# A change to a kernel

A Trainium2 kernel in Tile. Each change is traced through the code before it is run; then its result is given, and at the end why.

## The inputs

The reference program's inputs, by name, type and shape:

~~~text
L0_attn_x: float32 [2, 512, 512]
L0_attn_Wq: float32 [4096, 512]
L0_attn_Wk: float32 [1024, 512]
L0_attn_Wv: float32 [1024, 512]
L0_attn_Wo: float32 [512, 4096]
L0_attn_q_norm_w: float32 [128]
L0_attn_k_norm_w: float32 [128]
L0_ffn_gate_w: int32 [1376, 512]
L0_ffn_gate_s: float32 [1376]
L0_ffn_up_w: int32 [1376, 512]
L0_ffn_up_s: float32 [1376]
L0_ffn_down_w: int32 [512, 1376]
L0_ffn_down_s: float32 [512]
~~~

## The kernel

This version passes the check below. Parts that the changes do not touch are left out, as marked.

~~~python
import math
from contextlib import ExitStack
import concourse.bass as bass
import concourse.tile as tile
from concourse import mybir
from concourse.bass import ts
from concourse.masks import make_identity
from concourse._compat import with_exitstack
F32 = mybir.dt.float32
I32 = mybir.dt.int32
AF = mybir.ActivationFunctionType
ALU = mybir.AluOpType
AX = mybir.AxisListType
ENG = mybir.EngineType
P = 128
B, S, DM = 2, 512, 512
H, HKV, HD = 32, 8, 128
G = H // HKV
DFF = 1376
T = B * S
NT = T // P
NTB = S // P
NK = DM // P
NF = -(-DFF // P)
FL = DFF - (NF - 1) * P
KF = (NF - 1) // 2
Q = 32
NQ = P // Q
W3 = 3 * HD
WO = DM // 2
NTH = S // 2
H2 = P // 2
RMS_EPS = 1e-6
LN_EPS = 1e-5
NEG_INF = -1e30
MAX_INIT = 3e38
EARLY = 4
_START = 2 ** (-(2 ** (-(math.log2(H) - 3))))
SLOPES = [_START * _START**i for i in range(H)]
def pe(n):
    return max(0.14, n / 600)
TR = 0.107
def act(n, scaled=False):
    return 0.15 + 0.00084 * n + (0.1 if scaled else 0.0)
def dve(n):
    return 0.15 + 0.00106 * n
def pool_tt(n):
    return 0.27 + 0.00197 * n
def pool_ts(n):
    return 0.27 + 0.00083 * n
LAG = {"PE": 0.22, "DVE": 0.1, "ACT": 0.12, "POOL": 0.2, "SP": 0.1, "ACTQ": 0.1, "NONE": 0.0}
TABLE = 1.28
class Ring:
    def __init__(self, name, bufs, shape, dtype=F32, gate=None):
        self.name, self.bufs, self.shape, self.dtype = name, bufs, shape, dtype
        self.gate = gate
        self.pool = None
        self.slots = [None] * bufs
    def room(self):
        best = None
        for k, b in enumerate(self.slots):
            t = 0.0
            for u in b.users if b else ():
                if u["end"] is None:
                    break
                t = max(t, u["end"] + LAG[u["eng"]])
            else:
                if best is None or t < best[0]:
                    best = (t, k)
        return best
    def take(self, b):
        k = self.room()[1]
        self.slots[k] = b
        b.tile = self.pool.tile(self.shape, self.dtype, tag=f"{self.name}{k}", name=b.name, bufs=1)
class Buf:
    def __init__(self, ring, name):
        self.ring, self.name = ring, name
        self.users = []
        self.tile = None
    def __getitem__(self, i):
        return self.tile[i]
class Work:
    def __init__(self):
        self.ops = []
        self.wrote, self.read = {}, {}
    def add(self, costs, prio, fn, reads=(), writes=(), after=(), table=None, lag=0.0, port=False):
        op = {
            "costs": costs,
            "prio": prio,
            "fn": fn,
            "deps": set(id(o) for o in after),
            "obj": list(after),
            "takes": [],
            "end": None,
            "table": table,
            "lag": lag,
            "port": port,
            "n": len(self.ops),
        }
        deps = {id(o): o for o in after}
        for key in reads:
            o = self.wrote.get(key)
            assert o is not None, (key[0].name, key[1])
            deps[id(o)] = o
        for key in writes:
            o = self.wrote.get(key)
            if o is not None:
                deps[id(o)] = o
            for o in self.read.get(key, ()):
                deps[id(o)] = o
        for key in reads:
            if key not in writes:
                self.read.setdefault(key, []).append(op)
        for key in writes:
            self.wrote[key] = op
            self.read[key] = []
        bufs = []
        for key in list(reads) + list(writes):
            b = key[0]
            if b not in bufs:
                bufs.append(b)
        for b in bufs:
            op["takes"].append(b)
            b.users.append(op)
        op["deps"] = list(deps.values())
        self.ops.append(op)
        return op
    def emit(self):
        ops = self.ops
        left = [len(o["deps"]) for o in ops]
# ... lines 131 to 136 left out
        ready = []
        def at(o):
            t = 0.0
            for d in o["deps"]:
                t = max(t, d["end"] + d["lag"])
            return t
# ... lines 143 to 214 left out
def post_ln_block(
# ... lines 216 to 229 left out
    dwt: bass.AP,
    ds: bass.AP,
    out: bass.AP,
):
    nc = tc.nc
    PSUM = bass.MemoryType.PSUM
# ... lines 236 to 238 left out
    W = Work()
    vec = {"DVE": nc.vector, "POOL": nc.gpsimd}
    stages = {k: ctx.enter_context(ExitStack()) for k in ("all", "qkv", "att", "up", "down")}
    def open_pool(stage, name, bufs=1, side="left", space=None, **kw):
        if space is not None:
            kw["space"] = space
        return stages[stage].enter_context(tc.tile_pool(name=name, bufs=bufs, side=side, **kw))
    rings = {}
    def ring(stage, name, bufs, shape, dtype=F32, gate=None):
        r = Ring(name, bufs, shape, dtype, gate)
        rings.setdefault(stage, []).append(r)
        return r
    def fixed(ring_, name):
        return Buf(ring_, name)
    r_f = ring("psum", "f", 3, [P, S])
    r_sc = ring("psum", "sc", 2, [P, S])
    r_pt = ring("psum", "pt", 2, [P, S])
    r_po = ring("psum", "po", 1, [P, S])
    r_y = ring("all", "y", 1, [P, NT, DM])
    r_xT = ring("all", "xT", 2, [P, NK, S])
    r_sx = ring("all", "sx", 2, [P, 4, 2, S // 2])
    r_gs = ring("all", "gs", 1, [P, NF])
    r_us = ring("all", "us", 1, [P, NF])
    r_ds = ring("all", "ds", 1, [P, DM])
    r_qw = ring("all", "qw", 1, [P, 1])
    r_kw = ring("all", "kw", 1, [P, 1])
    r_id = ring("all", "ident", 1, [P, P])
    r_nh = ring("all", "nhalf", 1, [P, 2 * (G + 1)])
    r_ms = ring("all", "ms", 3, [P, 2, G + 1])
    r_inv = ring("all", "inv", 3, [P, 2, G + 1])
    r_nmax = ring("all", "nmax", 3, [P, NQ])
    r_den = ring("all", "den", 3, [P, NQ])
    r_rden = ring("all", "rden", 3, [P, NQ])
    r_stats = ring("all", "stats", 3, [P, 2, 6])
    r_mv = ring("all", "mv", 3, [P, 2])
    r_ve = ring("all", "ve", 3, [P, 1])
    r_rstd = ring("all", "rstd", 3, [P, 1])
    r_w = ring("qkv", "w", 2, [P, NK, 2, W3])
    r_tq = ring("qkv", "tq", 1, [P, 4, 2, W3])
    r_c = ring("qkv", "c", 2, [P, 2, 2, W3])
    r_sq = ring("qkv", "sq", 2, [P, 2, G + 1, HD])
    r_wo = ring("att", "wo", 2, [P, G, DM])
    r_to = ring("att", "to", 1, [P, 4, 2, WO])
    r_kT = ring("att", "kT", 2, [P, S])
    r_v = ring("att", "v", 2, [P, NTB, HD])
    r_qT = ring("att", "qT", 6, [P, NQ, G, Q])
    r_bias = ring("att", "bias", 2, [P, S])
    r_prT = ring("att", "prT", 5, [P, S])
    r_aT = ring("att", "aT", 3, [P, 2, G, P])
    r_so = ring("att", "so", 1, [P, 4, 2, P])
    r_rel = ring("att", "rel", 1, [P, S])
    r_vs = ring("att", "vs", 3, [P, HD])
    r_pr = [ring("att", f"pr{i}", 1, [P, NQ, (i + 1) * P]) for i in range(NTB)]
    for stage, side in (("all", "left"), ("qkv", "left"), ("att", "right")):
        for r in rings[stage]:
            r.pool = open_pool(stage, f"p_{r.name}", r.bufs, side)
    for r in rings["psum"]:
        r.pool = open_pool("all", f"p_{r.name}", r.bufs, space=PSUM)
    y = fixed(r_y, "y")
    gs_sb, us_sb, ds_sb = fixed(r_gs, "gs_sb"), fixed(r_us, "us_sb"), fixed(r_ds, "ds_sb")
    qw, kw = fixed(r_qw, "qw"), fixed(r_kw, "kw")
    ident, nhalf, rel = fixed(r_id, "ident"), fixed(r_nh, "nhalf"), fixed(r_rel, "rel")
    xT = [Buf(r_xT, f"xT_{b}") for b in range(B)]
    sx = [Buf(r_sx, f"sx_{b}") for b in range(B)]
    pr_of = [Buf(r_pr[i], f"pr{i}") for i in range(NTB)]
    A = lambda buf: (buf, 0)
    units = [(g, b, i) for g in range(HKV - 2) for b in range(B) for i in range(NTB)]
    units += [(g, b, i) for b in range(B) for g in (HKV - 2, HKV - 1) for i in range(NTB)]
    pairs = units[::2]
    NP = len(pairs)
    NU = len(units)
    first_pair = {}
    for p, (g, b, i) in enumerate(pairs):
        first_pair.setdefault(g, p)
    def load(mb, prio, fn, writes, reads=(), queue="SP", after=()):
        engine = {"SP": nc.sync, "ACTQ": nc.scalar}[queue]
        W.add({queue: mb / 0.3}, prio, lambda e: fn(engine), reads, writes, after)
    w_qkv, w_o = {}, {}
    def load_qkv(g, prio):
        w = Buf(r_w, f"w_{g}")
        w_qkv[g] = w
        src = wqt[:, ts(g, G * HD)].rearrange("(kc p) (n c) -> p kc n c", p=P, n=2)
        for kc in range(NK):
            at = prio + 0.01 * kc
            def queries(ns, kc=kc, at=at, queue="SP"):
                load(
                    0.13 * len(ns),
                    at,
                    lambda q: q.dma_start(
                        w[:, kc, ns[0] : ns[-1] + 1, : 2 * HD], src[:, kc, ns[0] : ns[-1] + 1]
                    ),
                    [(w, ("q", n, kc)) for n in ns],
                    queue=queue,
                )
            def other(n, kc=kc, at=at, queue="ACTQ"):
                load(
                    0.066,
                    at + 0.001,
                    lambda q: q.dma_start(
                        w[:, kc, n, 2 * HD :], (wkt, wvt)[n][ts(kc, P), ts(g, HD)]
                    ),
                    [(w, ("kv", n, kc))],
                    queue=queue,
                )
# ... lines 343 to 365 left out
    def load_x(b, kc, q, prio, queue="SP", parts=1):
        n = NTH // parts
        for k in range(parts):
# ... lines 369 to 377 left out
            )
    def x_keys(b, kcs, blocks):
        return [(xT[b], (kc, m)) for kc in kcs for m in blocks]
    def w_keys(g, kcs, ns=(0, 1)):
        w = w_qkv[g]
        return [(w, (k, n, kc)) for k in ("q", "kv") for kc in kcs for n in ns]
    def load_o(g, prio):
        wo = Buf(r_wo, f"wo_{g}")
        w_o[g] = wo
        load(
            1.05,
            prio,
            lambda q: q.dma_start(wo.tile, wot[ts(g, G * HD), :].rearrange("(h p) c -> p h c", p=P)),
            [A(wo)],
        )
    def start(e):
        make_identity(nc, ident.tile)
        nc.gpsimd.memset(nhalf.tile, -0.5)
    W.add({"POOL": 0.7}, -9.0, start, (), [A(ident), A(nhalf)])
    def idle(e):
        for k in range(14):
            nc.tensor.transpose(warm[:, ts(k % 4, P)], ident.tile, ident.tile)
# ... lines 400 to 412 left out
        for kc in range(NK):
# ... lines 414 to 449 left out
    lead = []
    def make_bias(g, prio):
        bg = Buf(r_bias, f"bias_{g}")
        bias[g] = bg
        for h in range(G):
# ... lines 455 to 463 left out
            )
    def rsqrt(dst, src, n, prio, dst_keys, src_keys):
        W.add(
            {"POOL": 0.4 + 0.157 * n},
            prio,
            lambda e: nc.gpsimd.tensor_tensor(
                dst(), src(), nhalf[:, :n], ALU.pow
            ),
            src_keys + [A(nhalf)],
            dst_keys,
        )
    def tensor(n, prio, dst, a, b, alu, reads, writes, who=("DVE", "POOL"), sbuf=None, after=()):
        cost = {"DVE": dve(n), "POOL": pool_tt(n)}
        W.add(
            {e: cost[e] for e in who},
            prio,
            lambda e: vec[e].tensor_tensor(dst(), a(), b(), alu),
            reads,
            writes,
            after,
            port=len(who) > 1 if sbuf is None else sbuf,
        )
    def sums_a(n, prio, s, a, s_key, a_keys, **kw):
        add, sub = ALU.add, ALU.subtract
        k = a_keys
        f = lambda r, c: (lambda: a(r, c))
        g = lambda j: (lambda: s(j))
        tensor(n, prio, g(0), f(1, 0), f(1, 1), add, k(1, 0) + k(1, 1), [s_key(0)], **kw)
        tensor(n, prio, g(2), f(0, 0), f(1, 0), sub, k(0, 0) + k(1, 0), [s_key(2)], **kw)
        tensor(n, prio, g(1), g(0), f(0, 0), sub, [s_key(0)] + k(0, 0), [s_key(1)], **kw)
        tensor(n, prio, g(3), f(0, 1), g(1), sub, k(0, 1) + [s_key(1)], [s_key(3)], **kw)
    def sums_b(n, prio, t, b, t_key, b_keys, **kw):
        sub = ALU.subtract
        k = b_keys
        f = lambda r, c: (lambda: b(r, c))
        g = lambda j: (lambda: t(j))
        tensor(n, prio, g(0), f(0, 1), f(0, 0), sub, k(0, 1) + k(0, 0), [t_key(0)], **kw)
        tensor(n, prio, g(1), f(1, 1), g(0), sub, k(1, 1) + [t_key(0)], [t_key(1)], **kw)
        tensor(n, prio, g(2), f(1, 1), f(0, 1), sub, k(1, 1) + k(0, 1), [t_key(2)], **kw)
        tensor(n, prio, g(3), f(1, 0), g(1), sub, k(1, 0) + [t_key(1)], [t_key(3)], **kw)
    PLAN = [
        (1, "a", (0, 0), (0, 0), True),
        (2, "c", (0, 1), (1, 0), True),
        (6, "a", 1, 1, False),
        (7, "a", 2, 2, False),
        (4, "a", (1, 1), 3, False),
        (5, "b", 0, 0, True),
        (3, "b", 3, (1, 1), False),
    ]
    def seven(prio, a, b, rows, width, depth, name, done, homes=(r_f, r_f, r_f)):
        banks = {k: Buf(home, f"p{k}_{name}") for k, home in zip("abc", homes)}
        def product(which, k, fa, fb, fresh):
            bank = banks[k]
            def mm(e):
                for c in range(depth):
                    nc.tensor.matmul(
                        bank[:rows, :width],
                        lhsT=a(fa, c),
                        rhs=b(fb, c),
                        start=(fresh and c == 0),
                        stop=(c == depth - 1),
                        skip_group_check=True,
                    )
            reads = a.keys(fa) + b.keys(fb) + ([] if fresh else [A(bank)])
            W.add({"PE": depth * pe(width)}, prio, mm, reads, [A(bank)])
        for which, k, fa, fb, fresh in PLAN:
            product(which, k, fa, fb, fresh)
            done(which, banks[k])
    class Factor:
        def __init__(self, ap, keys):
            self.ap, self.keys = ap, keys
        def __call__(self, f, c):
            return self.ap(f, c)
    def sums_x(b, q, prio, after=()):
        def blocks(r, k):
            return xT[b].tile.rearrange("p kc (q r c) -> p kc q r c", q=2, r=2)[
                :, 2 * k : 2 * k + 2, q, r, :
            ]
        sums_a(
            2 * P,
            prio,
            lambda j: sx[b][:, j, :, q * P : (q + 1) * P],
            blocks,
            lambda j: (sx[b], (j, q)),
            lambda r, k: x_keys(b, (2 * k, 2 * k + 1), (2 * q + r,)),
            after=after,
        )
    t_q, t_o = {}, {}
    def sums_q(g, prio):
        t = Buf(r_tq, f"tq_{g}_{len(W.ops)}")
        t_q[g] = t
        w = w_qkv[g]
        sums_b(
            2 * W3,
            prio,
            lambda j: t[:, j],
            lambda r, n: w[:, 2 * r : 2 * r + 2, n, :],
            lambda j: (t, j),
            lambda r, n: w_keys(g, (2 * r, 2 * r + 1), (n,)),
        )
    def sums_o(g, prio, after):
        t = Buf(r_to, f"to_{g}_{len(W.ops)}")
        t_o[g] = t
        w = w_o[g]
        sums_b(
            2 * WO,
            prio,
            lambda j: t[:, j],
            lambda r, n: w[:, 2 * r : 2 * r + 2, n * WO : (n + 1) * WO],
            lambda j: (t, j),
            lambda r, n: [A(w)],
            after=after,
        )
    c_of, qTs, kTs, vs, v2s, prTs, aTs = {}, {}, {}, {}, {}, {}, {}
    def copy_op(n, prio, dst, src, reads, writes, who=("ACT", "DVE")):
        def fn(e):
            if e == "ACT":
                nc.scalar.copy(dst(), src())
            else:
                vec[e].tensor_copy(dst(), src())
        cost = {"ACT": act(n), "DVE": dve(n), "POOL": 0.18 + 0.00086 * n}
        W.add({e: cost[e] for e in who}, prio, fn, reads, writes)
    def project_plain(p, prio):
        g, b, i = pairs[p]
        c = Buf(r_c, f"c_{p}")
        c_of[p] = c
        w = w_qkv[g]
        banks = {}
        for (r, n), rg in zip([(0, 0), (0, 1), (1, 0), (1, 1)], (r_f, r_f, r_f, r_po)):
            banks[r, n] = Buf(rg, f"pp_{r}_{n}")
        for kc in range(NK):
            for (r, n), bank in banks.items():
                def mm(e, r=r, n=n, kc=kc, bank=bank):
                    nc.tensor.matmul(
                        bank[:, :W3],
                        lhsT=xT[b][:, kc, ts(i + r, P)],
                        rhs=w[:, kc, n, :],
                        start=(kc == 0),
                        stop=(kc == NK - 1),
                    )
                reads = x_keys(b, (kc,), (i + r,)) + w_keys(g, (kc,), (n,)) + ([A(bank)] if kc else [])
                W.add({"PE": pe(W3)}, prio + 0.01 * kc + 0.004 * r, mm, reads, [A(bank)])
        for (r, n), bank in banks.items():
            copy_op(
                W3,
                prio + 0.1,
                lambda r=r, n=n: c[:, r, n, :],
                lambda bank=bank: bank[:, :W3],
                [A(bank)],
                [(c, (r, n))],
            )
    def project(p, prio):
        g, b, i = pairs[p]
        c = Buf(r_c, f"c_{p}")
        c_of[p] = c
        w = w_qkv[g]
        t = t_q[g]
        def copy(r, n, bank):
            copy_op(
                W3,
                prio,
                lambda: c[:, r, n, :],
                lambda: bank[:, :W3],
                [A(bank)],
                [(c, (r, n))],
            )
        def add(r, n, bank):
            tensor(
                W3,
                prio,
                lambda: c[:, r, n, :],
                lambda: bank[:, :W3],
                lambda: c[:, r, n, :],
                ALU.add,
                [A(bank), (c, (r, n))],
                [(c, (r, n))],
                ("DVE",),
            )
        def done(which, bank):
            if which == 1:
                copy(0, 0, bank)
            elif which == 2:
                add(0, 0, bank)
            elif which == 6:
                copy(0, 1, bank)
            elif which == 7:
                copy(1, 1, bank)
            elif which == 5:
                add(1, 1, bank)
            elif which == 4:
                copy(1, 0, bank)
            else:
                add(0, 1, bank)
        def a_ap(f, ch):
            if isinstance(f, tuple):
                return xT[b][:, 2 * f[1] + ch, ts(i + f[0], P)]
            return sx[b][:, f, ch, (i // 2) * P : (i // 2 + 1) * P]
        def a_keys(f):
            if isinstance(f, tuple):
                return x_keys(b, (2 * f[1], 2 * f[1] + 1), (i + f[0],))
            return [(sx[b], (f, i // 2))]
        def b_ap(f, ch):
            if isinstance(f, tuple):
                return w[:, 2 * f[0] + ch, f[1], :]
            return t[:, f, ch, :]
        def b_keys(f):
            if isinstance(f, tuple):
                return w_keys(g, (2 * f[0], 2 * f[0] + 1), (f[1],))
            return [(t, f)]
        seven(prio, Factor(a_ap, a_keys), Factor(b_ap, b_keys), P, W3, 2, f"q{p}", done)
    def heads(p, prio):
        g, b, i = pairs[p]
        cb = c_of[p]
        c = lambda r: cb[:, r].rearrange("p n w -> p (n w)")
        if i == 0:
            kTs[g, b] = Buf(r_kT, f"kT_{g}_{b}")
            vs[g, b] = Buf(r_v, f"v_{g}_{b}")
        kT, v = kTs[g, b], vs[g, b]
        sq = Buf(r_sq, f"sq_{p}")
        ms, inv = Buf(r_ms, f"ms_{p}"), Buf(r_inv, f"inv_{p}")
        for r in range(2):
            W.add(
                {"ACT": act(5 * HD) + 0.05},
                prio,
                lambda e, r=r: nc.scalar.activation(
                    sq[:, r].rearrange("p h d -> p (h d)"), c(r)[:, : 5 * HD], AF.Square
                ),
                [(cb, (r, 0)), (cb, (r, 1))],
                [(sq, r)],
            )
        for rs in ((0,), (1,)) if p == 0 else ((0, 1),):
            lo, hi = rs[0], rs[-1] + 1
            n = len(rs) * (G + 1)
            cut = lambda t, lo=lo, hi=hi: t[:, lo:hi]
            keys = lambda t, rs=rs: [(t, r) for r in rs]
            W.add(
                {"DVE": 0.15 + 0.135 * n},
                prio,
                lambda e, cut=cut: nc.vector.tensor_reduce(cut(ms), cut(sq), AX.X, ALU.add),
                keys(sq),
                keys(ms),
            )
            W.add(
                {"DVE": 0.2},
                prio,
                lambda e, cut=cut: nc.vector.tensor_scalar(
                    cut(ms), cut(ms), 1.0 / HD, RMS_EPS, ALU.mult, ALU.add
                ),
                keys(ms),
                keys(ms),
            )
            rsqrt(
                lambda cut=cut: cut(inv).rearrange("p r h -> p (r h)"),
                lambda cut=cut: cut(ms).rearrange("p r h -> p (r h)"),
                n,
                prio,
                keys(inv),
                keys(ms),
            )
            if p == 0:
                lead.append(W.ops[-1])
        for r in range(2):
            tensor(
                5 * HD,
                prio,
                lambda r=r: sq[:, r],
                lambda r=r: c(r)[:, : 5 * HD].rearrange("p (h d) -> p h d", h=G + 1),
                lambda r=r: inv[:, r].unsqueeze(2).to_broadcast([P, G + 1, HD]),
                ALU.mult,
                [(cb, (r, 0)), (cb, (r, 1)), (inv, r)],
                [(sq, r)],
            )
            copy_op(
                HD,
                prio + 0.2,
                lambda r=r: v[:, i + r, :],
                lambda r=r: c(r)[:, 5 * HD :],
                [(cb, (r, 1))],
                [(v, i + r)],
                ("ACT", "POOL"),
            )
        v2 = Buf(r_vs, f"vs_{p}")
        v2s[p] = v2
        copy_op(
            HD,
            prio + 0.2,
            lambda: v2[P // 2 :, :],
            lambda: c(0)[: P // 2, 5 * HD :],
            [(cb, (0, 1))],
            [A(v2)],
            ("ACT", "POOL"),
        )
        for r in range(2):
            key = f"{g}_{b}_{i + r}"
            pt = Buf(r_pt, f"ptq_{key}")
            qT = Buf(r_qT, f"qT_{key}")
            qTs[g, b, i + r] = qT
            def transposes(e, r=r, pt=pt):
                for h, k in enumerate((0, 1, 3, 4)):
                    nc.tensor.transpose(pt[:, ts(h, P)], sq[:, r, k, :], ident.tile)
            W.add({"PE": 4 * TR}, prio + 0.4, transposes, [(sq, r), A(ident)], [A(pt)])
            def evict(e, pt=pt, qT=qT):
                src = pt.tile.rearrange("p (h a r) -> p a h r", h=G, a=NQ)
                if e == "ACT":
                    nc.scalar.activation(qT.tile, src, AF.Copy, scale=qw.tile)
                else:
                    nc.vector.tensor_scalar_mul(qT.tile, src, qw.tile)
            W.add(
                {"ACT": act(S, True), "DVE": dve(S) + 0.05},
                prio + 0.4,
                evict,
                [A(pt), A(qw)],
                [A(qT)],
            )
        ptk = Buf(r_pt, f"ptk_{p}")
        def transposes_k(e):
            for r in range(2):
                nc.tensor.transpose(ptk[:, ts(r, P)], sq[:, r, 2, :], ident.tile)
        W.add({"PE": 2 * TR}, prio + 0.4, transposes_k, [(sq, 0), (sq, 1), A(ident)], [A(ptk)])
        W.add(
            {"DVE": 0.48},
# ... lines 785 to 793 left out
        key = f"{g}_{b}_{i}"
        qT, kT, pr = qTs[u], kTs[g, b], pr_of[i]
# ... lines 796 to 875 left out
        key = f"{g}_{b}_{i}"
# ... lines 877 to 885 left out
            def transposes(e, j=j, pt=pt, tiles=tiles):
                for k, a in enumerate(tiles):
                    nc.tensor.transpose(pt[:, ts(k, P)], pr[:, a, ts(j, P)], ident.tile)
# ... lines 889 to 921 left out
        rows = lambda t, lo, hi: t.tile.rearrange("p (a h r) -> p a h r", a=NQ, h=G)[:, lo:hi]
# ... lines 923 to 972 left out
    def accumulate(t, prio):
        def add(r, n, bank):
            cell = lambda: y[:, t + r, n * WO : (n + 1) * WO]
            key = (y, (t + r, n))
            tensor(
                WO, prio, cell, cell, lambda: bank[:, :WO], ALU.add, [A(bank), key], [key], ("DVE",)
            )
        def done(which, bank):
            if which in (1, 2):
                add(0, 0, bank)
            elif which == 6:
                add(0, 1, bank)
            elif which in (7, 5):
                add(1, 1, bank)
            elif which == 4:
                add(1, 0, bank)
            else:
                add(0, 1, bank)
        return done, add
    def project_out(p, prio):
# ... lines 993 to 1002 left out
        )
        def a_ap(f, ch):
            return aT[:, f[0], 2 * f[1] + ch, :] if isinstance(f, tuple) else so[:, f, ch, :]
        def a_keys(f):
            return [(aT, (f[0], 0)), (aT, (f[0], 1))] if isinstance(f, tuple) else [(so, f)]
        def b_ap(f, ch):
            if isinstance(f, tuple):
                return w[:, 2 * f[0] + ch, f[1] * WO : (f[1] + 1) * WO]
            return tt[:, f, ch, :]
        def b_keys(f):
            return [A(w)] if isinstance(f, tuple) else [(tt, f)]
        done, _ = accumulate(t, prio)
        seven(prio, Factor(a_ap, a_keys), Factor(b_ap, b_keys), P, WO, 2, f"o{p}", done)
    def layernorm(t, prio, dst, dst_keys, name):
        stats, mv = Buf(r_stats, f"stats_{name}"), Buf(r_mv, f"mv_{name}")
        ve, rstd = Buf(r_ve, f"ve_{name}"), Buf(r_rstd, f"rstd_{name}")
# ... lines 1019 to 1052 left out
    def norm1(t, prio):
# ... lines 1054 to 1059 left out
        def transposes(e):
            for kc in range(NK):
                nc.tensor.transpose(pt[:, ts(kc, P)], y[:, t, ts(kc, P)], ident.tile)
# ... lines 1063 to 1065 left out
        copy_op(
            S,
            prio,
            lambda: xb[:, :, ts(i, P)],
            lambda: pt.tile.rearrange("p (kc c) -> p kc c", kc=NK),
            [A(pt)],
            [(xb, i)],
        )
        if i == NTB - 1:
            tb = Buf(r_sx, f"tx_{b}")
            tx[b] = tb
            sums_b(
                2 * NTH,
                prio,
                lambda j: tb[:, j],
                lambda r, n: xb[:, 2 * r : 2 * r + 2, n * NTH : (n + 1) * NTH],
                lambda j: (tb, j),
                lambda r, n: [(xb, 2 * n), (xb, 2 * n + 1)],
# ... lines 1084 to 1086 left out
    for p in range(NP):
        g, b, i = pairs[p]
        u = 2 * p
        if p == first_pair[g]:
            if g > 0:
                load_qkv(g, u - 14.0)
                load_o(g, u - 10.0)
                make_bias(g, u - 2.0)
        if p == 0 or g != pairs[p - 1][0]:
            sums_q(g, u - 3.0)
        if p == 0:
            project_plain(p, u - 2.4)
        else:
            if g == 0 or (g == 1 and b == 0 and i == 0):
                sums_x(b, i // 2, u - 3.0, lead if p > 1 else ())
            project(p, u - 2.4)
        heads(p, u - 1.8)
        if p == 0 or g != pairs[p - 1][0]:
            sums_o(g, u + 1.0, lead)
        for k in range(2):
            scores(units[u + k], u + k)
            attend(units[u + k], u + k + 0.4)
        if i == NTB - 2:
            for q in (p - 1, p):
                project_out(q, u + 2.6 - 0.01 * (p - q))
                if g == HKV - 1:
                    for r in range(2):
                        norm1(b * NTB + pairs[q][2] + r, u + 2.8)
    last_heads = len(W.ops)
    def close(stage, opens, side, ends):
        def fn(e):
            stages[stage].close()
            for r in rings[opens]:
                r.pool = open_pool(opens, f"p_{r.name}", r.bufs, side, reuse_waits="tile")
        return W.add({"NONE": 0.0}, 0.0, fn, (), (), ends)
    def users(stage):
        seen = {}
        for o in W.ops:
            for b in o["takes"]:
                if b.ring in rings[stage]:
                    for u in b.users:
                        seen[u["n"]] = u
        return list(seen.values())
    gate_up = close("qkv", "up", "left", users("qkv"))
    gate_down = close("att", "down", "right", users("att"))
    r_wi = ring("up", "wi", 2, [P, 2, NK, P], I32, gate_up)
    r_wf = ring("up", "wf", 2, [P, 2, NK, P], F32, gate_up)
    r_sw = ring("up", "sw", 2, [P, 4, 2, P], F32, gate_up)
    r_gu = ring("up", "gu", 2, [P, 4, NTH], F32, gate_up)
    r_sg = ring("up", "sg", 1, [P, S], F32, gate_up)
    r_h0 = ring("up", "h0", 1, [P, NF, S], F32, gate_up)
    r_h1 = ring("down", "h1", 1, [P, NF, S], F32, gate_down)
    r_wd = ring("down", "wd", 1, [P, NF, DM], F32, gate_down)
    r_wdi = ring("down", "wdi", 2, [P, DM], I32, gate_down)
    r_td = ring("down", "td", 1, [P, 4, KF, WO], F32, gate_down)
    r_sh = ring("down", "sh", 2, [P, 4, KF, P], F32, gate_down)
    r_o = ring("down", "o", 2, [P, DM], F32, gate_down)
    load(0.01, -6.0, lambda q: q.dma_start(gs_sb.tile, gs), [A(gs_sb)])
    load(0.01, -6.0, lambda q: q.dma_start(us_sb.tile, us), [A(us_sb)])
    load(0.26, -6.0, lambda q: q.dma_start(ds_sb.tile, ds.to_broadcast([P, DM])), [A(ds_sb)])
    hT = {}
    def ffn_weights(fc, key, prio):
        f0, fw = fc * P, min(P, DFF - fc * P)
        wi, wf, sw = Buf(r_wi, f"wi_{key}"), Buf(r_wf, f"wf_{key}"), Buf(r_sw, f"sw_{key}")
        for k, src in enumerate((gwt, uwt)):
            load(
                0.26,
                prio - 1.5,
                lambda q, k=k, src=src: q.dma_start(
                    wi[:, k, :, :fw], src[:, f0 : f0 + fw].rearrange("(kc p) f -> p kc f", p=P)
                ),
                [(wi, k)],
            )
            copy_op(
                NK * fw,
                prio - 1.0,
                lambda k=k: wf[:, k, :, :fw],
                lambda k=k: wi[:, k, :, :fw],
                [(wi, k)],
                [(wf, k)],
                ("ACT", "POOL"),
            )
        sums_a(
            2 * fw,
            prio - 0.8,
            lambda j: sw[:, j, :, :fw],
            lambda r, k: wf[:, r, 2 * k : 2 * k + 2, :fw],
            lambda j: (sw, j),
            lambda r, k: [(wf, r)],
        )
        return wf, sw
    turn, finished = [0], []
    def ffn_up(fc, b, weights, prio):
        fw = min(P, DFF - fc * P)
        key = f"{fc}_{b}"
# ... lines 1182 to 1186 left out
        homes = ((r_f, r_f, r_f), (r_sc, r_sc, r_po))[turn[0] % 2]
        turn[0] += 1
        def copy(n, bank):
            copy_op(
                NTH,
                prio,
                lambda: gu[:fw, n, :],
                lambda: bank[:fw, :NTH],
                [A(bank)],
                [(gu, n)],
                ("ACT",),
            )
        def add(n, bank):
            tensor(
                NTH,
                prio,
                lambda: gu[:fw, n, :],
                lambda: bank[:fw, :NTH],
                lambda: gu[:fw, n, :],
                ALU.add,
                [A(bank), (gu, n)],
                [(gu, n)],
                ("DVE",),
            )
        def done(which, bank):
            if which == 1:
                copy(0, bank)
            elif which == 2:
                add(0, bank)
            elif which == 6:
                copy(1, bank)
            elif which == 7:
                copy(3, bank)
            elif which == 5:
                add(3, bank)
            elif which == 4:
                copy(2, bank)
            else:
                add(1, bank)
                finish()
        def finish():
# ... lines 1228 to 1247 left out
            W.add(
# ... lines 1249 to 1257 left out
                ),
                [(gu, 2), (gu, 3), A(us_sb), A(sg)],
                [(h, (fc, 0)), (h, (fc, 1))],
                port=True,
            )
            finished.append(W.ops[-1])
        def a_ap(f, ch):
            if isinstance(f, tuple):
                return wf[:, f[0], 2 * f[1] + ch, :fw]
            return sw[:, f, ch, :fw]
        def a_keys(f):
            return [(wf, f[0])] if isinstance(f, tuple) else [(sw, f)]
        def b_ap(f, ch):
            if isinstance(f, tuple):
                return xb[:, 2 * f[0] + ch, f[1] * NTH : (f[1] + 1) * NTH]
            return tb[:, f, ch, :]
        def b_keys(f):
            return [(xb, 2 * f[1]), (xb, 2 * f[1] + 1)] if isinstance(f, tuple) else [(tb, f)]
        seven(prio, Factor(a_ap, a_keys), Factor(b_ap, b_keys), fw, NTH, 2, f"h{key}", done, homes)
    base = NU + 3.0
    visits = [(fc, (0,)) for fc in range(EARLY)]
    visits += [(fc, (0, 1)) for fc in range(EARLY, NF)]
    visits += [(fc, (1,)) for fc in range(EARLY)]
    n = 0
    for fc, batches in visits:
        weights = ffn_weights(fc, f"{fc}_{batches[0]}", base + n)
        for b in batches:
            ffn_up(fc, b, weights, base + n)
            n += 1
    wd, td = Buf(r_wd, "wd"), Buf(r_td, "td")
    for fc in range(NF):
        fw = min(P, DFF - fc * P)
        wdi = Buf(r_wdi, f"wdi_{fc}")
        pace = [finished[EARLY + fc]]
        load(
            0.26,
            base + 4.0 + fc,
            lambda q, fc=fc, fw=fw, wdi=wdi: q.dma_start(
                wdi[:fw, :], dwt[fc * P : fc * P + fw, :]
            ),
            [A(wdi)],
            after=[finished[EARLY + fc - 1]],
        )
        tensor(
            DM,
            base + 4.5 + fc,
            lambda fc=fc, fw=fw: wd[:fw, fc, :],
            lambda fw=fw, wdi=wdi: wdi[:fw, :],
            lambda fw=fw: ds_sb[:fw, :],
            ALU.mult,
            [A(wdi), A(ds_sb)],
            [(wd, fc)],
            ("DVE",),
            sbuf=True,
            after=pace,
        )
    for c in range(KF):
        sums_b(
            WO,
            base + 16.0 + c,
            lambda j, c=c: td[:, j, c],
            lambda r, n, c=c: wd[:, KF * r + c, n * WO : (n + 1) * WO],
# ... lines 1320 to 1323 left out
    def ffn_down(t, prio):
# ... lines 1325 to 1327 left out
        homes = ((r_f, r_f, r_f), (r_sc, r_sc, r_po))[(t // 2) % 2]
# ... lines 1329 to 1338 left out
        done, add = accumulate(t, prio)
        def a_ap(f, ch):
            if isinstance(f, tuple):
                return h[:, KF * f[1] + ch, ts(i + f[0], P)]
            return sh[:, f, ch, :]
        def a_keys(f):
            return for_half(f[1]) if isinstance(f, tuple) else [(sh, f)]
        def b_ap(f, ch):
            if isinstance(f, tuple):
                return wd[:, KF * f[0] + ch, f[1] * WO : (f[1] + 1) * WO]
            return td[:, f, ch, :]
        def b_keys(f):
            if isinstance(f, tuple):
                return [(wd, KF * f[0] + c) for c in range(KF)]
            return [(td, (f, c)) for c in range(KF)]
# ... lines 1354 to 1394 left out
def kernel(**inputs):
# ... lines 1396 to 1400 left out
    def columns(v):
        padded = np.zeros(NF * P, v.dtype)
        padded[:DFF] = v
        return padded.reshape(NF, P).T
# ... lines 1405 to 1422 left out
    for name, v in laid_out.items():
        v = np.ascontiguousarray(v)
        arrays[f"in_{name}_dram"] = v
        args.append(
            nc.dram_tensor(
# ... lines 1428 to 1430 left out
    args.append(nc.dram_tensor("out_dram", (T, DM), F32, kind="ExternalOutput").ap())
# ... lines 1432 to 1436 left out
~~~

## The check

Each version is built for the chip and then run in the instruction-level simulator with its race detector on. The run must end, and the outputs must be finite and agree with the reference within bounds. A version can fail by a data race, a semaphore race, a deadlock, NaN or inf, wrong values, a read of memory that it has not written, or a refusal by the build. The simulator fills memory that was never written with NaN and refuses most reads of bytes that still belong to an earlier tile. Tile gives a tile its slot at its first write; tiles of one tag take their slots in the order in which the code first writes them, while other ready work may be reordered; a deadlock over slots is found when the kernel is built. The race detector takes semaphore waits and drains, with what follows from them, as order. Queue order serves between TensorE's matmuls and transposes, except in the row-tile case below; on another engine it does not order a compute instruction's write after an earlier compute instruction's read, whatever the distance. It also counts as data races, when nothing orders them, two engines on one PSUM bank and 32-partition quadrant, reads included; two matmuls from different row tiles of one tiling mode into one bank and quadrant; and two Pool instructions in which different Q7 cores both read or both write the same 16 partitions, the cores being counted from each operand's start partition. A wait on an engine's compute instruction covers its earlier compute instructions. Most reads of SBUF or PSUM bytes last written under another tensor's name are refused, padding included.

## Change 1, to the kernel above

~~~diff
--- before.py
+++ after.py
@@ -259,7 +259,6 @@
     r_sx = ring("all", "sx", 2, [P, 4, 2, S // 2])
     r_gs = ring("all", "gs", 1, [P, NF])
     r_us = ring("all", "us", 1, [P, NF])
-    r_ds = ring("all", "ds", 1, [P, DM])
     r_qw = ring("all", "qw", 1, [P, 1])
     r_kw = ring("all", "kw", 1, [P, 1])
     r_id = ring("all", "ident", 1, [P, P])
@@ -275,15 +274,17 @@
     r_rstd = ring("all", "rstd", 3, [P, 1])
     r_w = ring("qkv", "w", 2, [P, NK, 2, W3])
     r_tq = ring("qkv", "tq", 1, [P, 4, 2, W3])
+    r_lx = ring("qkv", "lx", 2, [P, 2, 3, P])
+    r_tw = ring("qkv", "tw", 1, [P, 2, 4, W3 // 2])
     r_c = ring("qkv", "c", 2, [P, 2, 2, W3])
-    r_sq = ring("qkv", "sq", 2, [P, 2, G + 1, HD])
+    r_sq = ring("qkv", "sq", 1, [P, 2, G + 1, HD])
     r_wo = ring("att", "wo", 2, [P, G, DM])
     r_to = ring("att", "to", 1, [P, 4, 2, WO])
     r_kT = ring("att", "kT", 2, [P, S])
     r_v = ring("att", "v", 2, [P, NTB, HD])
-    r_qT = ring("att", "qT", 6, [P, NQ, G, Q])
+    r_qT = ring("att", "qT", 4, [P, NQ, G, Q])
     r_bias = ring("att", "bias", 2, [P, S])
-    r_prT = ring("att", "prT", 5, [P, S])
+    r_prT = ring("att", "prT", 4, [P, S])
     r_aT = ring("att", "aT", 3, [P, 2, G, P])
     r_so = ring("att", "so", 1, [P, 4, 2, P])
     r_rel = ring("att", "rel", 1, [P, S])
@@ -295,11 +296,13 @@
     for r in rings["psum"]:
         r.pool = open_pool("all", f"p_{r.name}", r.bufs, space=PSUM)
     y = fixed(r_y, "y")
-    gs_sb, us_sb, ds_sb = fixed(r_gs, "gs_sb"), fixed(r_us, "us_sb"), fixed(r_ds, "ds_sb")
+    gs_sb, us_sb = fixed(r_gs, "gs_sb"), fixed(r_us, "us_sb")
     qw, kw = fixed(r_qw, "qw"), fixed(r_kw, "kw")
     ident, nhalf, rel = fixed(r_id, "ident"), fixed(r_nh, "nhalf"), fixed(r_rel, "rel")
     xT = [Buf(r_xT, f"xT_{b}") for b in range(B)]
     sx = [Buf(r_sx, f"sx_{b}") for b in range(B)]
+    sx_first = Buf(r_sx, "sx_first")
+    lx = [Buf(r_lx, f"lx_{b}") for b in range(B)]
     pr_of = [Buf(r_pr[i], f"pr{i}") for i in range(NTB)]
     A = lambda buf: (buf, 0)
     units = [(g, b, i) for g in range(HKV - 2) for b in range(B) for i in range(NTB)]
@@ -510,7 +513,7 @@
         (5, "b", 0, 0, True),
         (3, "b", 3, (1, 1), False),
     ]
-    def seven(prio, a, b, rows, width, depth, name, done, homes=(r_f, r_f, r_f)):
+    def seven(prio, a, b, rows, width, depth, name, done, homes=(r_f, r_f, r_f), plan=PLAN):
         banks = {k: Buf(home, f"p{k}_{name}") for k, home in zip("abc", homes)}
         def product(which, k, fa, fb, fresh):
             bank = banks[k]
@@ -526,7 +529,7 @@
                     )
             reads = a.keys(fa) + b.keys(fb) + ([] if fresh else [A(bank)])
             W.add({"PE": depth * pe(width)}, prio, mm, reads, [A(bank)])
-        for which, k, fa, fb, fresh in PLAN:
+        for which, k, fa, fb, fresh in plan:
             product(which, k, fa, fb, fresh)
             done(which, banks[k])
     class Factor:
@@ -534,21 +537,49 @@
             self.ap, self.keys = ap, keys
         def __call__(self, f, c):
             return self.ap(f, c)
-    def sums_x(b, q, prio, after=()):
-        def blocks(r, k):
-            return xT[b].tile.rearrange("p kc (q r c) -> p kc q r c", q=2, r=2)[
-                :, 2 * k : 2 * k + 2, q, r, :
-            ]
+    def sums_first(prio):
+        blocks = lambda r, k: xT[0][:, 2 * k : 2 * k + 2, ts(2 + r, P)]
         sums_a(
             2 * P,
             prio,
-            lambda j: sx[b][:, j, :, q * P : (q + 1) * P],
+            lambda j: sx_first[:, j, :, :P],
             blocks,
-            lambda j: (sx[b], (j, q)),
-            lambda r, k: x_keys(b, (2 * k, 2 * k + 1), (2 * q + r,)),
+            lambda j: (sx_first, j),
+            lambda r, k: x_keys(0, (2 * k, 2 * k + 1), (2 + r,)),
+        )
+    def sums_x(b, prio, after=()):
+        sums_a(
+            4 * P,
+            prio,
+            lambda j: sx[b][:, j],
+            lambda r, k: xT[b][:, 2 * k : 2 * k + 2, r * NTH : (r + 1) * NTH],
+            lambda j: (sx[b], j),
+            lambda r, k: x_keys(b, (2 * k, 2 * k + 1), (2 * r, 2 * r + 1)),
             after=after,
         )
-    t_q, t_o = {}, {}
+        for h in range(2):
+            sums_a(
+                P,
+                prio + 0.1,
+                lambda j, h=h: left_ap(b, h, j),
+                lambda r, k, h=h: left_ap(b, h, (r, k)),
+                lambda j, h=h: left_keys(b, h, j)[0],
+                lambda r, k, h=h: left_keys(b, h, (r, k)),
+                after=after,
+            )
+    def left_ap(b, h, f):
+        if f == 2:
+            f = (1, 0)
+        if isinstance(f, tuple):
+            return xT[b][:, 2 + f[1], ts(2 * h + f[0], P)]
+        return lx[b][:, h, min(f, 2)]
+    def left_keys(b, h, f):
+        if f == 2:
+            f = (1, 0)
+        if isinstance(f, tuple):
+            return x_keys(b, (2 + f[1],), (2 * h + f[0],))
+        return [(lx[b], (h, f))]
+    t_q, t_o, t_w = {}, {}, {}
     def sums_q(g, prio):
         t = Buf(r_tq, f"tq_{g}_{len(W.ops)}")
         t_q[g] = t
@@ -561,6 +592,25 @@
             lambda j: (t, j),
             lambda r, n: w_keys(g, (2 * r, 2 * r + 1), (n,)),
         )
+        tw = Buf(r_tw, f"tw_{g}_{len(W.ops)}")
+        t_w[g] = tw
+        for h in range(2):
+            sums_b(
+                W3 // 2,
+                prio + 0.1,
+                lambda j, h=h: tw[:, h, j],
+                lambda r, n, ap=lower_ap(g, h): ap((r, n)),
+                lambda j, h=h: (tw, (h, j)),
+                lambda r, n, keys=lower_keys(g, h): keys((r, n)),
+            )
+    def lower_ap(g, h):
+        w, t = w_qkv[g], t_q[g]
+        def ap(f):
+            cols = ts(f[1], W3 // 2)
+            return t[:, 3, f[0], cols] if h else w[:, 2 + f[0], 0, cols]
+        return ap
+    def lower_keys(g, h):
+        return lambda f: [(t_q[g], 3)] if h else w_keys(g, (2 + f[0],), (0,))
     def sums_o(g, prio, after):
         t = Buf(r_to, f"to_{g}_{len(W.ops)}")
         t_o[g] = t
@@ -583,6 +633,8 @@
                 vec[e].tensor_copy(dst(), src())
         cost = {"ACT": act(n), "DVE": dve(n), "POOL": 0.18 + 0.00086 * n}
         W.add({e: cost[e] for e in who}, prio, fn, reads, writes)
+    def cell_keys(c, r, n):
+        return [(c, (r, n, m)) for m in range(2)]
     def project_plain(p, prio):
         g, b, i = pairs[p]
         c = Buf(r_c, f"c_{p}")
@@ -610,9 +662,9 @@
                 lambda r=r, n=n: c[:, r, n, :],
                 lambda bank=bank: bank[:, :W3],
                 [A(bank)],
-                [(c, (r, n))],
-            )
-    def project(p, prio):
+                cell_keys(c, r, n),
+            )
+    def project_first(p, prio):
         g, b, i = pairs[p]
         c = Buf(r_c, f"c_{p}")
         c_of[p] = c
@@ -625,7 +677,7 @@
                 lambda: c[:, r, n, :],
                 lambda: bank[:, :W3],
                 [A(bank)],
-                [(c, (r, n))],
+                cell_keys(c, r, n),
             )
         def add(r, n, bank):
             tensor(
@@ -635,8 +687,8 @@
                 lambda: bank[:, :W3],
                 lambda: c[:, r, n, :],
                 ALU.add,
-                [A(bank), (c, (r, n))],
-                [(c, (r, n))],
+                [A(bank)] + cell_keys(c, r, n),
+                cell_keys(c, r, n),
                 ("DVE",),
             )
         def done(which, bank):
@@ -657,11 +709,11 @@
         def a_ap(f, ch):
             if isinstance(f, tuple):
                 return xT[b][:, 2 * f[1] + ch, ts(i + f[0], P)]
-            return sx[b][:, f, ch, (i // 2) * P : (i // 2 + 1) * P]
+            return sx_first[:, f, ch, :P]
         def a_keys(f):
             if isinstance(f, tuple):
                 return x_keys(b, (2 * f[1], 2 * f[1] + 1), (i + f[0],))
-            return [(sx[b], (f, i // 2))]
+            return [(sx_first, f)]
         def b_ap(f, ch):
             if isinstance(f, tuple):
                 return w[:, 2 * f[0] + ch, f[1], :]
@@ -671,6 +723,104 @@
                 return w_keys(g, (2 * f[0], 2 * f[0] + 1), (f[1],))
             return [(t, f)]
         seven(prio, Factor(a_ap, a_keys), Factor(b_ap, b_keys), P, W3, 2, f"q{p}", done)
+    FEWER = [PLAN[k] for k in (0, 2, 3, 5, 6)]
+    def project(p, prio):
+        g, b, _ = pairs[p]
+        cs = [Buf(r_c, f"c_{p + r}") for r in range(2)]
+        for r in range(2):
+            c_of[p + r] = cs[r]
+        w, t, tw = w_qkv[g], t_q[g], t_w[g]
+        W6 = W3 // 2
+        for h in range(2):
+            c = cs[h]
+            def lower_done(which, bank, c=c, h=h):
+                first, r, m = {
+                    1: (True, 0, 0),
+                    2: (False, 0, 0),
+                    6: (True, 0, 1),
+                    7: (True, 1, 1),
+                    4: (True, 1, 0),
+                    5: (False, 1, 1),
+                    3: (False, 0, 1),
+                }[which]
+                dst = lambda: c[:, r, 0, ts(m, W6)]
+                src = lambda: bank[:, :W6]
+                key = [(c, (r, 0, m))]
+                at = prio + 0.3 * h
+                if first:
+                    copy_op(W6, at, dst, src, [A(bank)], key)
+                else:
+                    tensor(W6, at, dst, src, dst, ALU.add, [A(bank)] + key, key, ("DVE",))
+            def a_ap(f, ch, h=h):
+                return left_ap(b, h, f)
+            def a_keys(f, h=h):
+                return left_keys(b, h, f)
+            low, low_keys = lower_ap(g, h), lower_keys(g, h)
+            def b_ap(f, ch, h=h, low=low):
+                return low(f) if isinstance(f, tuple) else tw[:, h, f]
+            def b_keys(f, h=h, low_keys=low_keys):
+                return low_keys(f) if isinstance(f, tuple) else [(tw, (h, f))]
+            seven(
+                prio + 0.3 * h,
+                Factor(a_ap, a_keys),
+                Factor(b_ap, b_keys),
+                P,
+                W6,
+                1,
+                f"l{p + h}",
+                lower_done,
+            )
+        for k in range(2):
+            at = prio + 0.6 + 0.5 * k
+            def cell(r, n, bank, first, k=k, at=at):
+                c = cs[r]
+                dst = lambda: c[:, k, n, :]
+                src = lambda: bank[:, :W3]
+                keys = cell_keys(c, k, n)
+                if first:
+                    copy_op(W3, at, dst, src, [A(bank)], keys)
+                else:
+                    tensor(W3, at, dst, src, dst, ALU.add, [A(bank)] + keys, keys, ("DVE",))
+            def done(which, bank, cell=cell):
+                if which == 1:
+                    cell(0, 0, bank, False)
+                elif which == 6:
+                    cell(0, 1, bank, True)
+                elif which == 7:
+                    cell(1, 1, bank, True)
+                    cell(1, 0, bank, False)
+                elif which == 5:
+                    cell(1, 1, bank, False)
+                else:
+                    cell(0, 1, bank, False)
+            def a_ap(f, ch, k=k):
+                if isinstance(f, tuple):
+                    return xT[b][:, 2 * f[1] + ch, ts(2 * f[0] + k, P)]
+                return sx[b][:, f, ch, ts(k, P)]
+            def a_keys(f, k=k):
+                if isinstance(f, tuple):
+                    return x_keys(b, (2 * f[1], 2 * f[1] + 1), (2 * f[0] + k,))
+                return [(sx[b], f)]
+            def b_ap(f, ch):
+                if isinstance(f, tuple):
+                    return w[:, 2 * f[0] + ch, f[1], :]
+                return t[:, f, ch, :]
+            def b_keys(f):
+                if isinstance(f, tuple):
+                    return w_keys(g, (2 * f[0], 2 * f[0] + 1), (f[1],))
+                return [(t, f)]
+            seven(
+                at,
+                Factor(a_ap, a_keys),
+                Factor(b_ap, b_keys),
+                P,
+                W3,
+                2,
+                f"q{p + k}",
+                done,
+                plan=FEWER,
+            )
+    squares = []
     def heads(p, prio):
         g, b, i = pairs[p]
         cb = c_of[p]
@@ -680,6 +830,8 @@
             vs[g, b] = Buf(r_v, f"v_{g}_{b}")
         kT, v = kTs[g, b], vs[g, b]
         sq = Buf(r_sq, f"sq_{p}")
+        if i == 0:
+            squares.clear()
         ms, inv = Buf(r_ms, f"ms_{p}"), Buf(r_inv, f"inv_{p}")
         for r in range(2):
             W.add(
@@ -688,9 +840,12 @@
                 lambda e, r=r: nc.scalar.activation(
                     sq[:, r].rearrange("p h d -> p (h d)"), c(r)[:, : 5 * HD], AF.Square
                 ),
-                [(cb, (r, 0)), (cb, (r, 1))],
+                cell_keys(cb, r, 0) + cell_keys(cb, r, 1),
                 [(sq, r)],
-            )
+                list(squares) if i else (),
+            )
+            if i == 0:
+                squares.append(W.ops[-1])
         for rs in ((0,), (1,)) if p == 0 else ((0, 1),):
             lo, hi = rs[0], rs[-1] + 1
             n = len(rs) * (G + 1)
@@ -730,7 +885,7 @@
                 lambda r=r: c(r)[:, : 5 * HD].rearrange("p (h d) -> p h d", h=G + 1),
                 lambda r=r: inv[:, r].unsqueeze(2).to_broadcast([P, G + 1, HD]),
                 ALU.mult,
-                [(cb, (r, 0)), (cb, (r, 1)), (inv, r)],
+                cell_keys(cb, r, 0) + cell_keys(cb, r, 1) + [(inv, r)],
                 [(sq, r)],
             )
             copy_op(
@@ -738,7 +893,7 @@
                 prio + 0.2,
                 lambda r=r: v[:, i + r, :],
                 lambda r=r: c(r)[:, 5 * HD :],
-                [(cb, (r, 1))],
+                cell_keys(cb, r, 1),
                 [(v, i + r)],
                 ("ACT", "POOL"),
             )
@@ -749,7 +904,7 @@
             prio + 0.2,
             lambda: v2[P // 2 :, :],
             lambda: c(0)[: P // 2, 5 * HD :],
-            [(cb, (0, 1))],
+            cell_keys(cb, 0, 1),
             [A(v2)],
             ("ACT", "POOL"),
         )
@@ -1096,10 +1251,13 @@
             sums_q(g, u - 3.0)
         if p == 0:
             project_plain(p, u - 2.4)
-        else:
-            if g == 0 or (g == 1 and b == 0 and i == 0):
-                sums_x(b, i // 2, u - 3.0, lead if p > 1 else ())
-            project(p, u - 2.4)
+        elif p == 1:
+            sums_first(u - 3.0)
+            project_first(p, u - 2.4)
+        elif i == 0:
+            if p in (2, first_pair[1]):
+                sums_x(b, u - 4.4, lead)
+            project(p, u - 3.4)
         heads(p, u - 1.8)
         if p == 0 or g != pairs[p - 1][0]:
             sums_o(g, u + 1.0, lead)
@@ -1141,9 +1299,9 @@
     r_td = ring("down", "td", 1, [P, 4, KF, WO], F32, gate_down)
     r_sh = ring("down", "sh", 2, [P, 4, KF, P], F32, gate_down)
     r_o = ring("down", "o", 2, [P, DM], F32, gate_down)
+    r_ds = ring("down", "ds", 1, [P, DM], F32, gate_down)
     load(0.01, -6.0, lambda q: q.dma_start(gs_sb.tile, gs), [A(gs_sb)])
     load(0.01, -6.0, lambda q: q.dma_start(us_sb.tile, us), [A(us_sb)])
-    load(0.26, -6.0, lambda q: q.dma_start(ds_sb.tile, ds.to_broadcast([P, DM])), [A(ds_sb)])
     hT = {}
     def ffn_weights(fc, key, prio):
         f0, fw = fc * P, min(P, DFF - fc * P)
@@ -1285,6 +1443,13 @@
             ffn_up(fc, b, weights, base + n)
             n += 1
     wd, td = Buf(r_wd, "wd"), Buf(r_td, "td")
+    ds_sb = Buf(r_ds, "ds_sb")
+    load(
+        0.26,
+        base + 3.0,
+        lambda q: q.dma_start(ds_sb.tile, ds.to_broadcast([P, DM])),
+        [A(ds_sb)],
+    )
     for fc in range(NF):
         fw = min(P, DFF - fc * P)
         wdi = Buf(r_wdi, f"wdi_{fc}")
~~~

### Trace

1. Hunks in order.
 - Rings: `r_ds` leaves stage "all". "qkv" gains `lx` (2 slots) and `tw` (1), and `sq` drops from 2 to 1. `qT` goes 6 to 4 and `prT` 5 to 4.
 - Buffers: `sx_first` is a third user of the two `sx` slots; `lx[b]` is new.
 - `seven` takes `plan`.
 - `sums_first` and a new `sums_x`, with `left_ap` and `left_keys`; factor 2 maps onto an xT block.
 - `sums_q` also fills `tw` through `lower_ap`.
 - `cell_keys` splits each c key in two halves.
 - The old `project` becomes `project_first`. The new `project` handles two pairs, with two nested products and two reduced plans on the `f` banks.
 - `heads` gets the new keys and an `after` on the squares.
 - The main loop calls `project` only when `i == 0`.
 - `ds` moves to "down", with its load at `base + 3.0`.

2. Space in bytes per partition, with 32-byte padding.
 - Old "all": y, xT and sx at 16384 each, ds 2048, ident 512, small tiles 1408, total 53120.
 - Old "qkv": 24576+12288+12288+10240 = 59392.
 - Old "att": 16384+8192+4096+4096+12288+4096+10240+12288+4096+2048+1536+20480 = 99840. The sum is 212352.
 - New: "all" 51072; "qkv" 59392+6144+6144-5120 = 66560; "att" 99840-4096-2048 = 93696. The sum is 211328, which is 1024 below the passing version.

3. Does the later phase fit? "up" is 8192·4+2048+22528 = 57344. "down" is 22528+22528+4096+20480+20480+4096+2048 = 96256. Then 51072+57344+96256 = 204672, inside 212992 (the Trainium skill's SBUF page gives about 208 KiB usable). If "down" opened while "qkv" was still open, 51072+66560+96256 = 213888 would not fit. That needs `gate_down` to go first. Every "qkv" user (w, tq, tw, lx, c, sq) feeds the last heads, whose kT, qT, v and v2 feed the last scores and attends, which are "att" users. `gate_up` is therefore ready earlier.

4. "down" now reaches down to 212992-96256 = 116736, while the old "qkv" region ended at 117632. So 896 bytes of the last right pool, `ds`, lie over old `sq` bytes. Is a wait missed? Pools are opened with `reuse_waits="tile"`, and all sq users precede the gate in emission. `ds_sb.tile` is written whole by its DMA before any read, so no old bytes are read.

5. Algebra of the outer level. FEWER takes PLAN entries 0, 2, 3, 5, 6, which are products 1, 6, 7 in bank a and 5, 3 in bank b. Omitted are 2, `(0, 1)x(1, 0)`, and 4, `(1, 1)x3`. Old results: C00=P1+P2, C01=P1+P6+P5+P3, C11=P1+P6+P7+P5, C10=P1+P6+P7+P4. New: `cell(0, 0, bank, False)` adds P1 to the nested P2. At 7, `cell(1, 1, bank, True)` then `cell(1, 0, bank, False)` give C11's start and add onto the nested P4. Products 5 and 3 add as before. All four agree.

6. Nested level. For h=0, left is `xT[b][:, 2 + f[1], ts(2 * h + f[0], P)]`, chunks 2 and 3, tokens 0–255, and right is `w[:, 2 + f[0], 0, cols]`: P2. For h=1, tokens 256–511 meet `t[:, 3, f[0], cols]`: P4. Outputs go to `cs[h][:, r, 0, ts(m, W6)]`, 192 columns each. `lower_done` copies on 1, 6, 7, 4 and adds on 2, 5, 3, the same table as the old project. Depth is 1; lhsT is [128,128], rhs [128,192], one bank. The first product in each bank carries start=True.

7. Is lx too small, with three slots for four sums? Factors 0, 1, 3 map by `min(f, 2)` to 0, 1, 2, all distinct. Factor 2 is written over xT block (1,0), that is chunk 2, token block 2h+1. The formula order is s0=a10+a11, s2=a00-a10 in place, s1=s0-a00, s3=a01-s1; a10 is never read after s2. No plan uses left factor (1,0) itself, and the reduced plan reads only `(0, 0)`, chunks 0 and 1, plus sx.

8. Who else reads that xT block? For b=1, `sums_x` comes at p=2 and no earlier projection uses b=1. For b=0 it comes at p=4, after `project_plain` (p=0) and `project_first` (p=1) were added. Those reads sit in `self.read[(xT, (2, m))]`, so the writing op depends on them, and the outer sums_a is registered before the inner one. The in-place op is a unit-for-unit `tensor_tensor`, which the engine runs in no two-port mode, so overlap cannot reorder it.

9. Dependencies for the new keys. `cell(0, 0, ..., False)` at k reads `(c, (k, 0, m))`; both nested loops ran before it and wrote r=0,1 and m=0,1. For n=1 the first visit is a copy (6 or 7). The printed heads lines all use `cell_keys`. Closures in loops bind h, k, c, cell through defaults; r, m, dst are locals of each call. `lower_ap` binds w and t when built, after `t_q[g] = t`.

10. Is there a PSUM bank race? At product 7 the copy may run on ACT while the add runs on DVE, both reading one bank with no edge in Work. The Trainium skill's PSUM page counts read against read as a collision. Tile, however, orders any two engines on one bank within a tensor, and the two accesses share one tile. That edge closes the race. The add has one PSUM operand only.

11. Do slots of `sx` lock up? sx_first, sx_1, sx_0 share two. `sums_first` needs blocks 2 and 3 of x0 and has prio -1; `sums_x(0)` needs all blocks and `lead`, prio 3.6. It cannot become ready before sums_first, so sx_first goes first and frees after p=1. The later `tx` buffers follow sx_0 and sx_1 as before.

12. `sq` has one slot. Could pair p+1 take it before pair p? `list(squares)` makes its squares follow those of p, which have then taken the slot. `c` has two slots and project needs both. A steal by c_{p+4} before c_{p+3} would jam, as would f or pt banks held by run-ahead work waiting for c or qT (now 4, two pairs). Such ops carry later priorities, and the working set of two pairs (2 c, 4 qT) fits. How strictly `emit` holds to priority is left out, so this stays a risk without a printed cycle.

13. `ds_sb` is defined before its lambdas run, its load precedes the multiply through `A(ds_sb)`, and `r_ds` joins `rings["down"]` before `emit` runs `close`, which reads that list late. Its gate is the one wd uses.

14. Forecast: algebra, keys and space close. The riskiest new access is s2 written over xT; the read list of step 8 and the order in `sums_a` close it. The remaining doubt is a slot deadlock while building, through the left-out emit, with qT and sq smaller and c taken two at a time.

Verdict before the run: it passes the check (chance of passing: 76 in 100).

### Result

The version passed the check.

## Why change 1 passed

A near version was refused by the build:

~~~text
ValueError: Not enough space for pool "p_pr3" with 8 kb per partition, max_allocated=0 in MemoryType.SB. There was 7.46875 kb per partition left
  Pool allocated at kernel.py:245
  line 1582, in kernel: post_ln_block(tc, *args)
~~~

From that version to this one (the hunks that bear on the fault; 3 others are left out):

~~~diff
--- before.py
+++ after.py
@@ -275,5 +275,5 @@
     r_w = ring("qkv", "w", 2, [P, NK, 2, W3])
     r_tq = ring("qkv", "tq", 1, [P, 4, 2, W3])
-    r_lx = ring("qkv", "lx", 2, [P, 2, 4, P])
+    r_lx = ring("qkv", "lx", 2, [P, 2, 3, P])
     r_tw = ring("qkv", "tw", 1, [P, 2, 4, W3 // 2])
     r_c = ring("qkv", "c", 2, [P, 2, 2, W3])
@@ -562,10 +562,22 @@
                 P,
                 prio + 0.1,
-                lambda j, h=h: lx[b][:, h, j],
-                lambda r, k, h=h: xT[b][:, 2 + k, ts(2 * h + r, P)],
-                lambda j, h=h: (lx[b], (h, j)),
-                lambda r, k, h=h: x_keys(b, (2 + k,), (2 * h + r,)),
+                lambda j, h=h: left_ap(b, h, j),
+                lambda r, k, h=h: left_ap(b, h, (r, k)),
+                lambda j, h=h: left_keys(b, h, j)[0],
+                lambda r, k, h=h: left_keys(b, h, (r, k)),
                 after=after,
             )
+    def left_ap(b, h, f):
+        if f == 2:
+            f = (1, 0)
+        if isinstance(f, tuple):
+            return xT[b][:, 2 + f[1], ts(2 * h + f[0], P)]
+        return lx[b][:, h, min(f, 2)]
+    def left_keys(b, h, f):
+        if f == 2:
+            f = (1, 0)
+        if isinstance(f, tuple):
+            return x_keys(b, (2 + f[1],), (2 * h + f[0],))
+        return [(lx[b], (h, f))]
     t_q, t_o, t_w = {}, {}, {}
     def sums_q(g, prio):
@@ -741,9 +753,7 @@
                     tensor(W6, at, dst, src, dst, ALU.add, [A(bank)] + key, key, ("DVE",))
             def a_ap(f, ch, h=h):
-                if isinstance(f, tuple):
-                    return xT[b][:, 2 + f[1], ts(2 * h + f[0], P)]
-                return lx[b][:, h, f]
+                return left_ap(b, h, f)
             def a_keys(f, h=h):
-                return x_keys(b, (2 + f[1],), (2 * h + f[0],)) if isinstance(f, tuple) else [(lx[b], (h, f))]
+                return left_keys(b, h, f)
             low, low_keys = lower_ap(g, h), lower_keys(g, h)
             def b_ap(f, ch, h=h, low=low):
~~~

The version holds because the SBUF pools fit, by a small margin. The line that keeps this is `r_lx = ring("qkv", "lx", 2, [P, 2, 3, P])`: 2·2·3·128·4 = 6144 bytes per partition, where the near version's `[P, 2, 4, P]` took 8192. Its message gives 7.46875 KiB left for `p_pr3`, which needs 4·512·4 = 8192 bytes, so it was 544 bytes short. The 2048 bytes saved leave 1504 spare.

The pools of "all", "qkv" and "att" are all open together and now sum to 211328. The message then puts the usable limit at 212832, given that the left-out hunks change no pool. The space rule comes from the message.

Three slots for four sums are right only because `left_ap` sends factor 2 to xT block (1, 0). `sums_a` reads that block for s0 and s2 and never afterwards; s1 uses s0 and s3 uses s1. Left factor `(1, 0)` occurs in no product of PLAN, and `left_keys` names the xT key, so the write waits for the readers registered earlier. Those include `project_plain` and `project_first` for batch 0.

On a chip. No chip run of this version is shown, and a pass in the simulator leaves that open.

The trace in hindsight. The forecast was right. Step 2 decided the space question and steps 7 and 8 the reuse of xT; their sums recount. Step 3's "inside 212992" uses the page's rounded figure; the message implies 212832, and 204672 and 211328 fit either. Step 4's 116736 and 896 rest on the same rounded figure; from 212832 they would be 116576 and 1056, and its argument is unchanged.

Step 12 is too broad: "makes its squares follow those of p" is true only for the second pair of a batch; the code has `list(squares) if i else ()`, so a pair with i == 0 gets no such edge.

Steps 11 and 12 leaned on `emit`, most of which is left out; the pass settles the doubt about a slot deadlock for this build. Step 10 rested on Tile's ordering of engines within a PSUM tensor, which agrees with the pass.

To carry over. When a change adds pools to a nearly full SBUF, sum the bytes of all stages open together. When a buffer is shrunk by writing a result over an input, check that every read of that input precedes the write and that the dependency key names the input.
